# A change to a kernel

A Trainium2 kernel in raw Bass. Each change is traced through the code before it is run; then its result is given, and at the end why.

## The inputs

From the reference program:

~~~python
kernel_name = 'mk_seq_postln_d1_jaxref_r4_5f6fe2'
~~~

The reference program's inputs, by name, type and shape:

~~~text
L0_attn_x: float32 [2, 2048, 256]
L0_attn_Wq: float32 [256, 1024]
L0_attn_Wk: float32 [256, 1024]
L0_attn_Wv: float32 [256, 1024]
L0_attn_Wproj: float32 [1024, 256]
L0_attn_q_rms_w: float32 [64]
L0_attn_k_rms_w: float32 [64]
L0_attn_omega: float32 [16]
L0_attn_u: float32 [16, 64]
L0_ffn_w1_w: float32 [1024, 256]
L0_ffn_w1_s: float32 [1024]
L0_ffn_w2_w: float32 [1024, 256]
L0_ffn_w2_s: float32 [1024]
L0_ffn_h1_w: float32 [1024, 1024]
L0_ffn_h1_s: float32 [1024]
L0_ffn_h2_w: float32 [1024, 1024]
L0_ffn_h2_s: float32 [1024]
L0_ffn_w3_w: float32 [256, 1024]
L0_ffn_w3_s: float32 [256]
~~~

## The kernel

This version passes the check below. Parts that the changes do not touch are left out, as marked.

~~~python
import concourse.bass as bass
from concourse import mybir
from contextlib import ExitStack
F32 = mybir.dt.float32
F32R = mybir.dt.float32r
I32 = mybir.dt.int32
ACT = mybir.ActivationFunctionType
ALU = mybir.AluOpType
AX = mybir.AxisListType
B, T, C = 2, 2048, 256
H, D = 16, 64
HID = 1024
P = 128
TT = T // P
KC = C // P
QB = 512
NQB = T // QB
TQ = QB // P
# ... lines 19 to 21 left out
CV = CB + 2
WCOLS = CV + 2 * D
NBIAS = 4
R_BIAS, R_SHIFT = D, 96
VCOLS = D + 2
HEADS = B * H
PAIRS = HEADS // 2
UNITS = [(qb, kt) for qb in range(NQB) for kt in range(TQ * (qb + 1))]
# ... lines 30 to 35 stand in the diff
HT = TT // 2
NXT = TT // 2
NTURN = NQB
SQ = 32
# ... lines 40 to 44 left out
def maxes_to(qb):
    return sum(1 for qt, _ in MAXES if qt // TQ <= qb)
def mode_of(v):
    qb, kt = UNITS[v]
    if kt - TQ * qb >= TQ // 2:
        return "F"
    return "F" if kt < TQ * qb and kt % TQ == TQ - 1 else "P"
MODES = [mode_of(v) for v in range(NU)]
# ... lines 53 to 58 stand in the diff
        extra.append((when, len(extra), step))
    for j in range(NXT):
        if j < 2:
            at(-9.5 + 0.01 * j, "x in", 0, j)
        at(-9.0 + 0.01 * j, "x", 0, j)
        at(H - 2.50 + 0.07 * j, "x in", 1, j)
        at(H - 2.38 + 0.07 * j, "x", 1, j)
    for p in range(PAIRS):
# ... lines 67 to 81 left out
        for s in range(2):
            n = 2 * p + s
            first = t0 - 0.66 if s == 0 else t0 + 0.015
# ... lines 85 to 88 left out
            for i, when in enumerate(turns):
                at(when, "turn", n, i)
            start, end = (turns[0] + 0.13, t0 + 0.24) if s == 0 else (t0 + 0.27, t0 + 1.08)
            for v, (qt, kc) in enumerate(MAXES):
                qb = qt // TQ
                when = max(start + (end - start) * v / (NM - 1), turns[qb] + 0.13)
                at(when, "max", n, v)
# ... lines 96 to 101 stand in the diff
        while extra and extra[0][0] <= until:
            step = extra.pop(0)[2]
            steps.append(step)
# ... lines 105 to 107 left out
    length = [min(TQ, TQ * (qb + 1) - kt) for qb, kt in UNITS]
    for u in range(HEADS * NU + LAG_LO):
# ... lines 110 to 126 left out
        last = u - LAG
        if last >= 0 and last < HEADS * NU:
            n, v = divmod(last, NU)
            qb, kt = UNITS[v]
            if kt == TQ * (qb + 1) - 1:
                steps.append(("take", n, qb))
                if qb == 0 and n:
                    steps.append(("sums", n - 1))
# ... lines 135 to 144 stand in the diff
            return ctx.enter_context(nc.sbuf_tensor(name, shape, dt))
        def pb(name):
# ... lines 147 to 164 stand in the diff
        x_rows = [sb(f"x_rows{i}", [P, 2, C]) for i in range(2)]
        k_split = [sb(f"k_split{i}", [P, T], F32R) for i in range(2)]
        k_ext = [sb(f"k_ext{i}", [P, T], F32R) for i in range(2)]
        q_ext = [sb(f"q_ext{i}", [P, T], F32R) for i in range(2)]
        q_max = [sb(f"q_max{i}", [P, T], F32R) for i in range(2)]
        q_twice = [sb(f"q_twice{i}", [P, QB], F32R) for i in range(Q_RING)]
        bias = [sb(f"bias{i}", [P, TT, NQB]) for i in range(2)]
        away = sb("away", [P, TT, NQB])
        key_no = sb("key_no", [P, TT])
# ... lines 174 to 181 stand in the diff
        gx, ge, gs, gp_sum = (sb(f"gate_{i}", [P, 2, TT]) for i in ("x", "e", "s", "sum"))
        c_all = sb("c_all", [P, 2, TT])
        bias_in = sb("bias_in", [P, 2, 2, 2, TT], F32R)
        bias_out = sb("bias_out", [P, P])
        kq_hi = [sb(f"kq_hi{i}", [P, QB], F32R) for i in range(2)]
        kq_lo = [sb(f"kq_lo{i}", [P, QB], F32R) for i in range(2)]
        maxes = sb("maxes", [P, TT, NQB])
# ... lines 189 to 207 left out
        ps_v = [pb(f"ps_v{i}") for i in range(2)]
# ... lines 209 to 226 left out
        pj_full = sem("pj_full")
        pj_raw = sem("pj_raw")
        pj_free = sem("pj_free")
        ss_done = sem("ss_done")
        root = sem("root")
# ... lines 232 to 235 left out
        v_done = sem("v_done")
        bias_done = sem("bias_done")
        tr_full = sem("tr_full")
# ... lines 239 to 253 left out
        lo_by = {"P": sem("lo_by_gp"), "D": sem("lo_by_dve")}
        pv_hi = sem("pv_hi")
        pv_lo = sem("pv_lo")
        y_done = sem("y_done")
# ... lines 258 to 264 stand in the diff
        GATE = 3 + 2 * GATE_PARTS
        ROOT = 3 + 3 * (ROOT_PARTS - 1)
        def units_before(n, qb):
# ... lines 268 to 317 left out
        def _(sp):
# ... lines 319 to 323 left out
            for step in steps:
# ... lines 325 to 369 left out
                if step[0] == "twice":
                    n, qb = step[1:]
                    s, grp = n % 2, n * NQB + qb
                    cols = slice(qb * QB, (qb + 1) * QB)
                    turned(sp, n, qb)
                    if grp >= Q_RING:
                        sp.wait_ge(st_full, units_before(*divmod(grp - Q_RING, NQB)))
                    for half_rows in (slice(0, D), slice(D, P)):
                        sp.dma_start(q_twice[grp % Q_RING][half_rows, :].bitcast(F32),
                                     q_max[s][0:D, cols].bitcast(F32)).then_inc(q_dup[grp % Q_RING], 16)
                if step[0] == "shift":
                    n, qb = step[1:]
                    grp = n * NQB + qb
                    sp.wait_ge(shifted, grp + 1)
                    for a in range(P // SQ):
                        row = q_ext[n % 2][R_SHIFT:R_SHIFT + 1, qb * QB:(qb + 1) * QB].bitcast(F32).rearrange("o (t p) -> o t p", t=TQ)
                        sp.dma_start(row[:, :, a * SQ:(a + 1) * SQ], shift_rows[grp % 2][a * SQ:a * SQ + TQ, :]).then_inc(row_in[grp % 2], 16)
                if step[0] == "take":
# ... lines 388 to 394 stand in the diff
                        sp.wait_ge(y_out_done[i], 16 * NQB // 2 * (n + 1))
                    sp.dma_start(sums[:, n % 2, :], yt_dram[n, D, :].rearrange("(p t) -> p t", p=P)).then_inc(sums_in[n % 2], 16)
                if step[0] == "sums out":
# ... lines 398 to 405 stand in the diff
            def link(ins):
                made[0] += 1
                ins.then_inc(s_cg, 1)
                gp.wait_ge(s_cg, made[0])
            link(nc.gpsimd.memset(ident[:], 0.0))
            link(nc.gpsimd.affine_select(out=ident[:], in_=ident[:], compare_op=ALU.not_equal, fill=1.0, base=0,
                                        pattern=[[-1, P]], channel_multiplier=1))
# ... lines 413 to 421 left out
            link(nc.gpsimd.affine_select(out=mask_f, in_=mask_f, compare_op=ALU.is_ge, fill=NEG,
                                        base=0, pattern=[[1, P]], channel_multiplier=-1))
            link(nc.gpsimd.affine_select(out=mask_row[:, QB - P:QB], in_=mask_row[:, QB - P:QB], compare_op=ALU.is_ge, fill=NEG,
                                        base=0, pattern=[[-1, P]], channel_multiplier=1))
# ... lines 426 to 443 left out
            for step in steps:
                if step[0] == "weights":
# ... lines 446 to 452 left out
                    for k in range(KC):
                        gp.wait_ge(w_first, KC * p + k + 1)
                        nc.gpsimd.tensor_tensor(w_lo[:, k, :], w_in[:, k, :], w_hi[:, k, :].bitcast(F32), ALU.subtract).then_inc(w_done, 1)
                if step[0] == "values in":
                    n, i = step[1:]
                    s, rows = n % 2, slice(i % 2 * HT, (i % 2 + 1) * HT)
                    v = raw[:, :, CV + s * D:CV + (s + 1) * D]
                    if i == 0:
                        gp.wait_ge(pj_free, TT * (n // 2 + 1))
                        if n >= 2:
                            gp.wait_ge(pv_hi, NU * (n - 1))
                            gp.wait_ge(pv_lo, count_of("PD", NU * (n - 1)))
                    if i < 2:
                        nc.gpsimd.tensor_tensor(v_main[s][:, rows, 0:D], v[:, rows, :], one[:, 0:1].unsqueeze(2).broadcast_to([P, HT, D]), ALU.mult).then_inc(v_hi, 1)
                    elif i < 4:
                        gp.wait_ge(v_hi, 2 * n + i - 1)
                        nc.gpsimd.tensor_tensor(v_rest[s][:, rows, 0:D], v[:, rows, :], v_main[s][:, rows, 0:D].bitcast(F32), ALU.subtract).then_inc(v_done, 1)
                    else:
                        nc.gpsimd.tensor_tensor(v_full[s][:, :, :, 0:D], v.rearrange("p (g t) d -> p g t d", t=TQ)[:, :, TQ // 2:, :],
                                                one[:, 0:1].unsqueeze(2).unsqueeze(3).broadcast_to([P, NQB, TQ // 2, D]), ALU.mult).then_inc(v_done, 1)
                if step[0] == "values":
# ... lines 474 to 479 stand in the diff
            def softplus_start():
                act.wait_ge(s_cv, 7)
                nc.scalar.activation(ge[:, 0, :], gs[:, 0, :], ACT.Exp).then_inc(s_ce, 1)
            for step in steps:
                if step[0] == "x":
# ... lines 485 to 488 left out
                    nc.scalar.activation(xt_hi[:, :, j * 2 * P:(j + 1) * 2 * P],
                                         bank[:].rearrange("p (k t) -> p k t", k=KC), ACT.Copy).then_inc(xt_first, 1)
                    if i == NXT - 1:
                        softplus_start()
                if step[0] == "project":
                    p, t = step[1:]
                    act.wait_ge(pj_full, TT * p + t + 1)
# ... lines 496 to 539 left out
        def _(dve):
# ... lines 541 to 605 left out
            for step in steps:
# ... lines 607 to 719 left out
                if step[0] == "most":
                    n, qb = step[1:]
                    dve.wait_ge(mx_free, NM * n + maxes_to(qb))
                    grp = n * NQB + qb
                    if grp >= 2:
                        dve.wait_ge(shifted, grp - 1)
                    nc.vector.tensor_reduce(neg_max[grp % 2][:, 0:TQ], maxes[:, qb * TQ:(qb + 1) * TQ, 0:qb + 1],
                                            AX.X, ALU.max, negate=True).then_inc(nm_done, 1)
                if step[0] == "shift":
                    n, qb = step[1:]
                    grp = n * NQB + qb
                    dve.wait_ge(nm_done, grp + 1)
                    if grp >= 2:
                        dve.wait_ge(row_in[grp % 2], 16 * (P // SQ) * (grp // 2))
                    nc.vector.transpose(shift_rows[grp % 2][:], neg_max[grp % 2][:].bitcast(F32)).then_inc(shifted, 1)
# ... lines 735 to 738 left out
                if step[0] == "take":
                    n, qb = step[1:]
                    grp = n * NQB + qb
                    dve.wait_ge(pv_hi, units_before(n, qb))
# ... lines 743 to 749 stand in the diff
                    nc.vector.reciprocal(sums[:, n % 2, :], sums[:, n % 2, :]).then_inc(sums_done, 1)
        @block.tensor
        def _(pe):
            pe.wait_ge(s_cg, IDENT_MADE)
            for step in steps:
                if step[0] == "x":
# ... lines 756 to 758 left out
                    if b == 0:
                        pe.wait_ge(xb_in[j // 4], 16)
                        rows = x_first[j // 4][:, j % 4, :, :]
                    else:
                        pe.wait_ge(xr_in[j % 2], 16 * (j // 2 + 1))
                        rows = x_rows[j % 2][:]
                    if b == 1 and j == 0:
                        pe.wait_ge(pj_free, TT * (PAIRS // B))
# ... lines 767 to 770 left out
                    for k in range(KC):
                        for t in range(2):
                            last = nc.tensor.transpose(bank[:, (2 * k + t) * P:(2 * k + t + 1) * P],
# ... lines 774 to 811 left out
                if step[0] == "scores":
# ... lines 813 to 830 left out
                    if diag:
                        last = nc.tensor.matmul(ps_s[u_ % 2][:, off:off + P], ident_r[:], mask_kq[:], start=False, stop=True)
                    last.then_inc(st_full, 1)
                if step[0] == "values":
# ... lines 835 to 837 left out
                    grp = n * NQB + qb
# ... lines 839 to 842 left out
                    if kt == 0 and grp >= 2:
                        pe.wait_ge(y_done, grp - 1)
                    if MODES[v] == "F":
                        pe.wait_ge(ex_done, u_ + 1)
                        nc.tensor.matmul(bank[0:VCOLS, off:QB], v_full[s][:, kt // TQ, kt % TQ - TQ // 2, :], e_all[:, u_ % E_RING, off:QB],
                                         start=False, stop=kt == TQ * (qb + 1) - 1, skip_group_check=True).then_inc(pv_hi, 1)
# ... lines 849 to 855 left out
                if step[0] == "values rest":
                    n, v = step[1:]
                    u_, s = NU * n + v, n % 2
                    qb, kt = UNITS[v]
                    off = max(0, kt - TQ * qb) * P
                    i = count_of("PD", u_)
# ... lines 862 to 872 stand in the diff
def split_sum(nc, out, pairs):
    terms = [(a, c) for (ah, al), (ch, cl) in pairs for a, c in ((ah, ch), (ah, cl), (al, ch))]
    for i, (a, c) in enumerate(terms):
        last = nc.tensor.matmul(out, a, c, start=i == 0, stop=i == len(terms) - 1)
    return last
def stage_target(item, half, table):
    hi, lo, row, narrow = table[item]
    if narrow:
# ... lines 881 to 887 stand in the diff
            return ctx.enter_context(nc.sbuf_tensor(name, shape, dt))
        def pb(name):
# ... lines 890 to 927 stand in the diff
        y_scaled = sem("up_y_scaled")
        yhi_done = sem("up_yhi_done")
# ... lines 930 to 936 stand in the diff
        ln_done = sem("up_ln_done")
        x1_out = sem("up_x1_out")
        xt_full = sem("up_xt_full")
        xt_hi = sem("up_xt_hi")
# ... lines 941 to 945 left out
        lo_done = sem("up_lo_done")
        l2_full = sem("up_l2_full")
        gelu_done = sem("up_gelu_done")
# ... lines 949 to 956 stand in the diff
        def over_blocks(eng, first_x, body):
            first_x(0)
            body(0, True, True)
# ... lines 960 to 975 stand in the diff
            for j in range(2):
                head = i * NTOK // T * H + 2 * c + j
                sp.dma_start(y_in[j * D:(j + 1) * D, m % YR, :], yt_dram[head, 0:D, tok]).then_inc(y_load[m % YR], 16)
                sp.dma_start(r_in[j * D:(j + 1) * D, m % 2, :], recip_dram[head, tok].partition_broadcast(D)).then_inc(y_load[m % YR], 16)
        def store_x1(sp, i):
            rows = x1_dram[bass.ds(i * NTOK, NTOK), :].rearrange("(t p) c -> p t c", p=P)
            sp.wait_ge(xt_full, 2 * (i + 1))
            sp.dma_start(rows, x_tok[:]).then_inc(x1_out, 16)
        def sp_body(i, more, first):
            sp = nc.sync
            if more:
                load_x(sp, i + 1)
                for c in range(OC - 1):
                    load_y(sp, i + 1, c)
            for o in range(OC):
                if more and o == 1:
                    load_y(sp, i + 1, OC - 1)
                if more and o == TURN:
                    store_x1(sp, i + 1)
                sp.wait_ge(gelu_done, 2 + OC * i + o + 1)
# ... lines 996 to 1041 stand in the diff
            for s in stored:
                act.sem_inc(s, 1)
            def weights(r):
                act.wait_ge(wt_full, r + 1)
                out = stage_target(r // 2, r % 2, table)[0]
# ... lines 1047 to 1063 stand in the diff
                    nc.scalar.activation(x_hi[:, :, 2 * e * P:2 * (e + 1) * P],
                                         ps_t[e][:].rearrange("p (k t) -> p k t", k=KC), ACT.Copy).then_inc(xt_hi, 1)
            def body(i, more, first):
                for o in range(OC):
                    if first:
                        weights(FIRST + 2 * o)
                        weights(FIRST + 2 * o + 1)
                    act.wait_ge(l1_full, OC * i + o + 1)
                    if o == 0:
                        act.wait_ge(par, 48)
                        act.wait_ge(wp_done, 2)
                    nc.scalar.activation(silu[:, o % 2, :], ps_1[o % 2][:], ACT.Silu, scale=scale[:, 0, o:o + 1]).then_inc(silu_done, 1)
                    act.wait_ge(l1_free, 2 + OC * i + o + 1)
                    nc.scalar.activation(p_hi[:, o, :], prod[:, o % 2, :], ACT.Copy).then_inc(hi_done, 1)
                    if more and o >= OC - 2:
                        split_y(i + 1, o - (OC - 2))
                for o in range(OC):
# ... lines 1081 to 1084 left out
                        turn_x(i + 1)
                    act.wait_ge(l2_full, OC * i + o + 1)
                    act.wait_ge(stored[o % AR], 1 + 16 * ((OC // AR) * i + o // AR))
                    nc.scalar.activation(gelu[:, o % AR, :], ps_h[o % 2][:], ACT.Gelu, scale=scale[:, 2, o:o + 1]).then_inc(gelu_done, 1)
# ... lines 1089 to 1096 stand in the diff
        def _(dve):
            dve.sem_inc(xt_free, 2)
            dve.sem_inc(l1_free, 2)
            dve.sem_inc(lo_done, 2)
            def weights(r):
                dve.wait_ge(wt_hi, r + 1)
                hi, lo = stage_target(r // 2, r % 2, table)
                src = ps_t[r % 2][:].rearrange("p (o k c) -> p o k c", o=2, k=2) if table[r // 2][3] \
                    else ps_t[r % 2][:].rearrange("p (k c) -> p k c", k=4)
                nc.vector.tensor_tensor(lo, src, hi.bitcast(F32), ALU.subtract).then_inc(wt_free, 1)
# ... lines 1107 to 1113 stand in the diff
                for e in range(2):
                    tok = slice(2 * e, 2 * (e + 1))
                    nc.vector.tensor_tensor(x_tok[:, tok, :], ps_1[e][:].rearrange("p (t c) -> p t c", t=2), x_tok[:, tok, :],
                                            ALU.add).then_inc(sum_done, 1)
                dve.wait_ge(sum_done, 2 * (i + 1))
                for t in range(NT):
                    last = nc.vector.bn_stats(stats[:, t, :], x_tok[:, t, :])
                last.then_inc(bn_done, 1)
                dve.wait_ge(bn_done, 2 * i + 1)
                nc.vector.memset(rs[:, 0, :], 1.0)
                for t in range(NT):
                    last = nc.vector.bn_aggr(mean_var[:, t, :], stats[:, t, :])
                last.then_inc(bn_done, 1)
# ... lines 1127 to 1129 left out
                for t in range(NT):
                    last = nc.vector.tensor_scalar(x_tok[:, t, :], x_tok[:, t, :], mean_var[:, t, 0:1], rs[:, 1, t:t + 1],
                                                   ALU.subtract, ALU.mult)
                last.then_inc(ln_done, 1)
            for k in range(2):
# ... lines 1135 to 1143 stand in the diff
                    cut = slice(2 * e * P, 2 * (e + 1) * P)
                    nc.vector.tensor_tensor(x_lo[:, :, cut], ps_t[e][:].rearrange("p (k t) -> p k t", k=KC),
                                            x_hi[:, :, cut].bitcast(F32), ALU.subtract).then_inc(xt_free, 1)
            def body(i, more, first):
                for o in range(OC):
                    if first:
# ... lines 1150 to 1153 left out
                    nc.vector.scalar_tensor_tensor(prod[:, o % 2, :], ps_2[o % 2][:], scale[:, 1, o:o + 1], silu[:, o % 2, :],
                                                   ALU.mult, ALU.mult).then_inc(l1_free, 1)
                    dve.wait_ge(hi_done, OC * i + o + 1)
                    nc.vector.tensor_tensor(p_lo[:, o, :], prod[:, o % 2, :], p_hi[:, o, :].bitcast(F32), ALU.subtract).then_inc(lo_done, 1)
                if more:
                    first_x(i + 1)
# ... lines 1160 to 1171 stand in the diff
                    pe.wait_ge(wt_free, r - 1)
                for q in range(4):
# ... lines 1174 to 1182 stand in the diff
                if c == 0:
                    pe.wait_ge(wp_done, 2)
                    pe.wait_ge(l1_free, 2 + OC * i)
                for t in range(NT):
                    out = ps_1[t // 2][:, t % 2 * C:(t % 2 + 1) * C]
                    tok = slice(t * P, (t + 1) * P)
                    for j, (y, w) in enumerate(((y_hi, wp_hi), (y_hi, wp_lo), (y_lo, wp_hi))):
                        last = nc.tensor.matmul(out, y[:, m % 2, tok], w[:, c, :], start=c == 0 and t % 2 == 0 and j == 0,
                                                stop=c == OC - 1 and j == 2, skip_group_check=True)
                last.then_inc(y_used, 1)
            def turn_x(i):
                pe.wait_ge(ln_done, i + 1)
                for e in range(2):
                    pe.wait_ge(xt_free, 2 * i + e + 1)
                    for k in range(KC):
                        for t in range(2):
                            last = nc.tensor.transpose(ps_t[e][:, (2 * k + t) * P:(2 * k + t + 1) * P],
                                                       x_tok[:, 2 * e + t, k * P:(k + 1) * P], ident[:])
                    last.then_inc(xt_full, 1)
            def body(i, more, first):
                for o in range(OC):
# ... lines 1204 to 1211 left out
                    split_sum(nc, ps_2[o % 2][:], [((w2_hi[:, k, col], w2_lo[:, k, col]), (x_hi[:, k, :], x_lo[:, k, :]))
                                                   for k in range(KC)]).then_inc(l1_full, 1)
                if first:
                    pe.wait_ge(wt_free, NW)
                for o in range(OC):
# ... lines 1217 to 1223 left out
                    for k in range(OC):
                        if o == 0:
                            pe.wait_ge(lo_done, 2 + OC * i + k + 1)
                        for j, (w, p) in enumerate(((h1_hi, p_hi), (h1_lo, p_hi), (h1_hi, p_lo))):
                            last = nc.tensor.matmul(ps_h[o % 2][:], w[:, k, col], p[:, k, :], start=k == 0 and j == 0,
                                                    stop=k == OC - 1 and j == 2)
# ... lines 1230 to 1236 stand in the diff
    ctx = ExitStack()
    with ctx:
        def sb(name, shape, dt=F32):
            return ctx.enter_context(nc.sbuf_tensor(name, shape, dt))
        def pb(name):
            return ctx.enter_context(nc.psum_tensor(name, [P, 512], F32))
        def sem(name):
            return ctx.enter_context(nc.semaphore(name))
        ident = sb("dn_ident", [P, P])
        stage = [sb(f"dn_stage{i}", [P, 8 * P]) for i in range(2)]
        h2_hi, h2_lo = sb("h2_hi", [P, OC, HID], F32R), sb("h2_lo", [P, OC, HID], F32R)
        w3_hi, w3_lo = sb("w3_hi", [P, OC, C], F32R), sb("w3_lo", [P, OC, C], F32R)
        scale = sb("dn_scale", [P, OC])
# ... lines 1250 to 1252 left out
        gelu = sb("dn_gelu", [P, 2, NTOK])
        b_hi, b_lo = sb("b_hi", [P, OC, NTOK], F32R), sb("b_lo", [P, OC, NTOK], F32R)
        x_tok = sb("dn_x", [P, NT, C])
# ... lines 1256 to 1259 left out
        power = sb("dn_power", [P, NT])
# ... lines 1261 to 1263 left out
        par = sem("dn_par")
        made = sem("dn_made")
        staged = [sem(f"dn_staged{i}") for i in range(2)]
        wt_full = sem("dn_wt_full")
        wt_hi = sem("dn_wt_hi")
        wt_free = sem("dn_wt_free")
        a_load = sem("dn_a_load")
        x_load = sem("dn_x_load")
# ... lines 1272 to 1286 left out
        rows = [(h2_w, slice(i * P, (i + 1) * P)) for i in range(OC)] + [(w3_w, slice(i * P, (i + 1) * P)) for i in range(KC)]
        NW = 2 * len(table)
        def over_blocks(eng, split_a, body):
            split_a(0)
            body(0, True, True)
            for i in range(1, NBLK - 1):
                body(i, True, False)
            body(NBLK - 1, False, False)
# ... lines 1295 to 1335 left out
            def weights(r):
                act.wait_ge(wt_full, r + 1)
                nc.scalar.activation(stage_target(r // 2, r % 2, table)[0], ps_t[r % 2][:].rearrange("p (k c) -> p k c", k=4),
                                     ACT.Copy).then_inc(wt_hi, 1)
# ... lines 1340 to 1369 left out
            def weights(r):
                dve.wait_ge(wt_hi, r + 1)
                hi, lo = stage_target(r // 2, r % 2, table)
                nc.vector.tensor_tensor(lo, ps_t[r % 2][:].rearrange("p (k c) -> p k c", k=4), hi.bitcast(F32),
                                        ALU.subtract).then_inc(wt_free, 1)
# ... lines 1375 to 1416 left out
        def _(pe):
# ... lines 1418 to 1420 left out
            def weights(r):
                pe.wait_ge(staged[(r // 2) % 2], 16 * (r // 4 + 1))
                if r >= 2:
                    pe.wait_ge(wt_free, r - 1)
                for q in range(4):
                    last = nc.tensor.transpose(ps_t[r % 2][:, q * P:(q + 1) * P],
                                               stage[(r // 2) % 2][:, (4 * (r % 2) + q) * P:(4 * (r % 2) + q + 1) * P], ident[:])
                last.then_inc(wt_full, 1)
            for r in range(2):
                weights(r)
            def body(i, more, first):
                for o in range(OC):
# ... lines 1433 to 1438 left out
                    for k in range(OC):
                        if o == 0:
                            pe.wait_ge(alo_done, 1 + OC * i + k + 1)
                        for j, (w, p) in enumerate(((h2_hi, a_hi), (h2_lo, a_hi), (h2_hi, a_lo))):
                            last = nc.tensor.matmul(ps_h[o % 2][:], w[:, k, col], p[:, k, :], start=k == 0 and j == 0,
                                                    stop=k == OC - 1 and j == 2)
                    last.then_inc(l3_full, 1)
                if first:
                    pe.wait_ge(wt_free, NW)
                for t in range(NT):
                    tok = slice(t * P, (t + 1) * P)
                    pe.wait_ge(l4_free, 2 + NT * i + t - 1)
                    for k in range(OC):
                        if t == 0:
                            pe.wait_ge(blo_done, 2 + OC * i + k + 1)
                        for j, (p, w) in enumerate(((b_hi, w3_hi), (b_hi, w3_lo), (b_lo, w3_hi))):
                            last = nc.tensor.matmul(ps_o[t % 2][:, 0:C], p[:, k, tok], w[:, k, :], start=k == 0 and j == 0,
                                                    stop=k == OC - 1 and j == 2)
                    last.then_inc(l4_full, 1)
            over_blocks(pe, lambda i: None, body)
def program(nc, a, out):
    yt = nc.dram_tensor("yt", (B * H, D + 1, T), F32, kind="Internal").ap()
    recip = nc.dram_tensor("recip_sums", (B * H, T), F32, kind="Internal").ap()
# ... lines 1462 to 1471 stand in the diff
          "L0_attn_u": (H, D), "L0_ffn_w1_w": (HID, C), "L0_ffn_w1_s": (HID,), "L0_ffn_w2_w": (HID, C),
          "L0_ffn_w2_s": (HID,), "L0_ffn_h1_w": (HID, HID), "L0_ffn_h1_s": (HID,), "L0_ffn_h2_w": (HID, HID),
          "L0_ffn_h2_s": (HID,), "L0_ffn_w3_w": (C, HID), "L0_ffn_w3_s": (C,)}
# ... lines 1475 to 1481 left out
    for name, shape in SHAPES.items():
# ... lines 1483 to 1489 left out
~~~

## The check

Each version is built for the chip and then run in the instruction-level simulator with its race detector on. The run must end, and the outputs must be finite and agree with the reference within bounds. A version can fail by a data race, a semaphore race, a deadlock, NaN or inf, wrong values, a read of memory that it has not written, or a refusal by the build. The simulator fills memory that was never written with NaN and refuses most reads of bytes that still belong to an earlier tile.

## Change 1, to the kernel above

~~~diff
--- before.py
+++ after.py
@@ -30,6 +30,12 @@
 MAXES = [(qt, kc) for qt in range(TT) for kc in range(qt // TQ + 1)]
 NU, NM = len(UNITS), len(MAXES)
 LAG, LAG_LO = 2, 4
+NTOK = 512
+NBLK = B * T // NTOK
+OC = HID // P
+NT = NTOK // P
+STAGES = 4
+STAGE = 8 * P
 IDENT_MADE = 2
 GP_CONSTANTS = 8 + H + 5 + 14
 E_RING, HI_RING, LO_RING, Q_RING = 3, 4, 3, 3
@@ -53,6 +59,38 @@
 def count_of(modes, u):
     n, v = divmod(u, NU)
     return n * sum(m in modes for m in MODES) + sum(m in modes for m in MODES[:v])
+class Kept:
+    def __init__(self, nc, ctx):
+        def sem(name):
+            return ctx.enter_context(nc.semaphore(name))
+        def room(*uses):
+            for n, use in enumerate(uses):
+                with ExitStack() as short:
+                    stack = ctx if n == len(uses) - 1 else short
+                    yield [stack.enter_context(nc.sbuf_tensor(name, shape, dt)) for name, shape, dt in use]
+        (self.ident, self.sums), = room([("ident", [P, P], F32), ("sums", [P, 2, TT], F32)])
+        stage = [(f"up_stage{i}", [P, 8 * P], F32) for i in range(STAGES)]
+        first, late, (self.xt_hi, self.xt_lo) = room(
+            [*stage, ("up_y_first", [P, OC, NTOK], F32)],
+            [("up_stages", [P, STAGES, 8 * P], F32), ("p_lo", [P, OC, NTOK], F32R)],
+            [("xt_hi", [P, KC, T], F32R), ("xt_lo", [P, KC, T], F32R)])
+        *self.stage, self.y_first = first
+        self.p_lo = late[-1]
+        (self.r_first, self.x_tok, self.r_in), (self.gelu, self.x_hi, self.x_lo), (self.raw,) = room(
+            [("up_r_first", [P, OC, NTOK], F32), ("x_tok", [P, NT, C], F32), ("r_in", [P, 2, NTOK], F32)],
+            [("gelu", [P, AR, NTOK], F32), ("x_hi", [P, KC, NTOK], F32R), ("x_lo", [P, KC, NTOK], F32R)],
+            [("raw", [P, TT, WCOLS], F32)])
+        (self.wp_in,), (self.silu, self.prod), (self.sq,) = room(
+            [("wp_in", [P, OC, C], F32)],
+            [("silu", [P, 2, NTOK], F32), ("prod", [P, 2, NTOK], F32)],
+            [("sq", [P, 2 * TQ, 4 * D], F32)])
+        (self.y_hi,), (self.y_out,) = room([("y_hi", [P, 2, NTOK], F32R)], [("y_out", [P, 2, QB], F32)])
+        self.staged = [sem(f"up_staged{i}") for i in range(STAGES)]
+        self.wp_load = sem("up_wp_load")
+        self.x_load = sem("up_x_load")
+        self.first_load = sem("up_first_load")
+        self.first_scaled = sem("up_first_scaled")
+        self.y_out_done = [sem(f"y_out_done{i}") for i in range(2)]
 def attention_steps():
     extra = []
     def at(when, *step):
@@ -96,6 +134,14 @@
                 if v + 1 == maxes_to(qb):
                     at(when + 0.001, "most", n, qb)
                     at(when + 0.002, "shift", n, qb)
+    for i in range(STAGES):
+        at(HEADS - 3.0 + 0.1 * i, "stage", i)
+    at(HEADS - 2.55, "out weights")
+    for c in range(OC):
+        at(HEADS - 2.4 + 0.1 * c, "first y", c)
+        at(HEADS - 1.4 + 0.1 * c, "first r", c)
+        at(HEADS - 0.36 + 0.03 * c, "first scale", c)
+    at(HEADS - 0.5, "first x")
     extra.sort()
     steps, done, twice, turned = [], 0, 0, set()
     def extras(until):
@@ -135,10 +181,9 @@
                 if qb == 1 and n:
                     steps.append(("sums out", n - 1))
         extras(done / sum(length))
-    steps += [("sums", HEADS - 1), ("sums out", HEADS - 1)]
     assert not extra
     return steps
-def attention(nc, x, wq, wk, wv, q_rms_w, k_rms_w, omega, u, yt_dram, recip_dram, rows_dram):
+def attention(nc, x, wq, wk, wv, q_rms_w, k_rms_w, omega, u, yt_dram, recip_dram, rows_dram, kept, w1_w, w2_w, wproj):
     ctx = ExitStack()
     with ctx:
         def sb(name, shape, dt=F32):
@@ -147,18 +192,15 @@
             return ctx.enter_context(nc.psum_tensor(name, [P, 512], F32))
         def sem(name):
             return ctx.enter_context(nc.semaphore(name))
-        ident = sb("ident", [P, P])
+        ident, raw, sq, y_out, sums = kept.ident, kept.raw, kept.sq, kept.y_out, kept.sums
         ident_r = sb("ident_r", [P, P], F32R)
         mask_kq = sb("mask_kq", [P, P], F32R)
         mask_row = sb("mask_row", [P, QB], mybir.dt.bfloat16)
-        xt_hi = sb("xt_hi", [P, KC, T], F32R)
-        xt_lo = sb("xt_lo", [P, KC, T], F32R)
+        xt_hi, xt_lo = kept.xt_hi, kept.xt_lo
         w_in = sb("w_in", [P, KC, WCOLS])
         w_hi = sb("w_hi", [P, KC, WCOLS], F32R)
         w_lo = sb("w_lo", [P, KC, WCOLS], F32R)
         wg = sb("wg", [P, KC, H])
-        raw = sb("raw", [P, TT, WCOLS])
-        sq = sb("sq", [P, 2 * TQ, 4 * D])
         v_main = [sb(f"v_main{i}", [P, TT, VCOLS], F32R) for i in range(2)]
         v_rest = [sb(f"v_rest{i}", [P, TT, VCOLS], F32R) for i in range(2)]
         v_full = [sb(f"v_full{i}", [P, NQB, TQ // 2, VCOLS]) for i in range(2)]
@@ -174,8 +216,6 @@
         e_all = sb("e_all", [P, E_RING, QB])
         e_hi = sb("e_hi", [P, HI_RING, QB], F32R)
         e_lo = sb("e_lo", [P, LO_RING, QB], F32R)
-        y_out = sb("y_out", [D + 1, 2, QB])
-        sums = sb("sums", [P, 2, TT])
         sumsq = sb("sumsq", [P, 4, TT])
         mean_sq = sb("mean_sq", [P, 4, TT])
         newton = sb("newton", [P, 4, TT])
@@ -258,7 +298,7 @@
         sums_in = [sem(f"sums_in{i}") for i in range(2)]
         sums_done = sem("sums_done")
         sums_out = [sem(f"sums_out{i}") for i in range(2)]
-        y_out_done = [sem(f"y_out_done{i}") for i in range(2)]
+        y_out_done = kept.y_out_done
         steps = attention_steps()
         works = [s for s in steps if s[0] in ("project", "turn") or s[0] == "root" and s[2] == 0 or s[0] == "x" and s[1] == 1]
         work_no = {step: i for i, step in enumerate(works)}
@@ -388,7 +428,7 @@
                     n, qb = step[1:]
                     grp = n * NQB + qb
                     sp.wait_ge(y_done, grp + 1)
-                    sp.dma_start(yt_dram[n, :, qb * QB:(qb + 1) * QB], y_out[:, grp % 2, :]).then_inc(y_out_done[grp % 2], 16)
+                    sp.dma_start(yt_dram[n, :, qb * QB:(qb + 1) * QB], y_out[0:D + 1, grp % 2, :]).then_inc(y_out_done[grp % 2], 16)
                 if step[0] == "sums":
                     n = step[1]
                     for i in range(2):
@@ -398,8 +438,32 @@
                     n = step[1]
                     sp.wait_ge(sums_done, n + 1)
                     sp.dma_start(recip_dram[n, :].rearrange("(p t) -> p t", p=P), sums[:, n % 2, :]).then_inc(sums_out[n % 2], 16)
-            for i in range(2):
-                sp.wait_ge(sums_out[i], 16 * HEADS // 2)
+                if step[0] == "stage":
+                    i = step[1]
+                    if i == 0:
+                        sp.wait_ge(pj_full, TT * PAIRS)
+                    w, cut = weight_rows(w1_w, w2_w, None)[i]
+                    sp.dma_start(kept.stage[i][:].rearrange("p (r c) -> p r c", c=C), w[cut, :].rearrange("(r p) c -> p r c", p=P)).then_inc(kept.staged[i], 16)
+                if step[0] == "out weights":
+                    sp.wait_ge(ss_done, NQB * PAIRS)
+                    sp.dma_start(kept.wp_in[:], wproj.rearrange("(k p) c -> p k c", p=P)).then_inc(kept.wp_load, 16)
+                if step[0] == "first y":
+                    c = step[1]
+                    for j in range(2):
+                        sp.dma_start(kept.y_first[j * D:(j + 1) * D, c, :], yt_dram[2 * c + j, 0:D, 0:NTOK]).then_inc(kept.first_load, 16)
+                if step[0] == "first r":
+                    c = step[1]
+                    if c == 0:
+                        sp.wait_ge(tr_full, NTURN * HEADS)
+                        sp.wait_ge(v_done, 3 * HEADS)
+                        for i in range(2):
+                            sp.wait_ge(sums_out[i], 16 * H // 2)
+                    for j in range(2):
+                        sp.dma_start(kept.r_first[j * D:(j + 1) * D, c, :], recip_dram[2 * c + j, 0:NTOK].partition_broadcast(D)).then_inc(kept.first_load, 16)
+                if step[0] == "first x":
+                    sp.dma_start(kept.x_tok[:], x[0:NTOK, :].rearrange("(t p) c -> p t c", p=P)).then_inc(kept.x_load, 16)
+            sp.wait_ge(sums_out[0], 16 * HEADS // 2)
+            sp.wait_ge(sums_out[1], 16 * (HEADS // 2 - 1))
         @block.gpsimd
         def _(gp):
             made = [0]
@@ -474,6 +538,11 @@
                     n, v = step[1:]
                     if MODES[v] == "P":
                         take_rest(gp, nc.gpsimd, n, v)
+                if step[0] == "first scale":
+                    c = step[1]
+                    if c == 0:
+                        gp.wait_ge(kept.first_load, 16 * 4 * OC)
+                    nc.gpsimd.tensor_tensor(kept.y_first[:, c, :], kept.y_first[:, c, :], kept.r_first[:, c, :], ALU.mult).then_inc(kept.first_scaled, 1)
         @block.scalar
         def _(act):
             nc.scalar.preload_act_table(ACT.Exp)
@@ -743,7 +812,7 @@
                     dve.wait_ge(pv_lo, count_of("PD", units_before(n, qb)))
                     if grp >= 2:
                         dve.wait_ge(y_out_done[grp % 2], 16 * (grp // 2))
-                    nc.vector.tensor_copy(y_out[:, grp % 2, :], ps_v[grp % 2][0:D + 1, :]).then_inc(y_done, 1)
+                    nc.vector.tensor_copy(y_out[0:D + 1, grp % 2, :], ps_v[grp % 2][0:D + 1, :]).then_inc(y_done, 1)
                 if step[0] == "sums out":
                     n = step[1]
                     dve.wait_ge(sums_in[n % 2], 16 * (n // 2 + 1))
@@ -862,11 +931,6 @@
                     rest_taken(pe, u_)
                     nc.tensor.matmul(ps_v[(n * NQB + qb) % 2][0:VCOLS, off:QB], v_main[s][:, kt, :], e_lo[:, i % LO_RING, off:QB],
                                      start=False, stop=kt - TQ * qb == TQ // 2 - 1, skip_group_check=True).then_inc(pv_lo, 1)
-NTOK = 512
-NBLK = B * T // NTOK
-OC = HID // P
-NT = NTOK // P
-STAGES = 4
 AR = 4
 YR = 3
 TURN = 6
@@ -881,7 +945,10 @@
         cut = slice((row + 2 * half) * P, (row + 2 * half + 2) * P)
         return [w[:, :, cut].rearrange("p k (o c) -> p o k c", o=2) for w in (hi, lo)]
     return [w[:, 4 * half:4 * half + 4, row * P:(row + 1) * P] for w in (hi, lo)]
-def ffn_up(nc, yt_dram, recip_dram, x, wproj, x1_dram, w1_w, w1_s, w2_w, w2_s, h1_w, h1_s, a_dram):
+def weight_rows(w1_w, w2_w, h1_w):
+    return [(w, slice(4 * i * P, 4 * (i + 1) * P)) for w in (w1_w, w2_w) for i in range(2)] \
+        + [(h1_w, slice(i * P, (i + 1) * P)) for i in range(OC)]
+def ffn_up(nc, yt_dram, recip_dram, x, x1_dram, w1_w, w1_s, w2_w, w2_s, h1_w, h1_s, a_dram, kept):
     ctx = ExitStack()
     with ctx:
         def sb(name, shape, dt=F32):
@@ -890,38 +957,31 @@
             return ctx.enter_context(nc.psum_tensor(name, [P, 512], F32))
         def sem(name):
             return ctx.enter_context(nc.semaphore(name))
-        ident = sb("up_ident", [P, P])
-        stage = [sb(f"up_stage{i}", [P, 8 * P]) for i in range(STAGES)]
+        ident, stage, x_tok = kept.ident, kept.stage, kept.x_tok
         w1_hi, w1_lo = sb("w1_hi", [P, KC, HID], F32R), sb("w1_lo", [P, KC, HID], F32R)
         w2_hi, w2_lo = sb("w2_hi", [P, KC, HID], F32R), sb("w2_lo", [P, KC, HID], F32R)
         h1_hi, h1_lo = sb("h1_hi", [P, OC, HID], F32R), sb("h1_lo", [P, OC, HID], F32R)
         scale = sb("up_scale", [P, 3, OC])
-        x_tok = sb("x_tok", [P, NT, C])
         stats = sb("up_stats", [P, NT, 6])
         mean_var = sb("up_mean_var", [P, NT, 2])
         rs = sb("up_rs", [P, 2, NT])
         power = sb("up_power", [P, NT])
-        x_hi, x_lo = sb("x_hi", [P, KC, NTOK], F32R), sb("x_lo", [P, KC, NTOK], F32R)
-        silu = sb("silu", [P, 2, NTOK])
-        prod = sb("prod", [P, 2, NTOK])
-        p_hi, p_lo = sb("p_hi", [P, OC, NTOK], F32R), sb("p_lo", [P, OC, NTOK], F32R)
-        gelu = sb("gelu", [P, AR, NTOK])
+        p_hi, p_lo = sb("p_hi", [P, OC, NTOK], F32R), kept.p_lo
         wp_hi, wp_lo = sb("wp_hi", [P, OC, C], F32R), sb("wp_lo", [P, OC, C], F32R)
         y_in = sb("y_in", [P, YR, NTOK])
-        r_in = sb("r_in", [P, 2, NTOK])
-        y_hi, y_lo = sb("y_hi", [P, 2, NTOK], F32R), sb("y_lo", [P, 2, NTOK], F32R)
-        wp_in = [t[:].rearrange("p a (k c) -> p (a k) c", c=C) for t in (silu, prod)]
+        y_hi, y_lo = kept.y_hi, sb("y_lo", [P, 2, NTOK], F32R)
+        gelu, x_hi, x_lo, r_in, silu, prod = kept.gelu, kept.x_hi, kept.x_lo, kept.r_in, kept.silu, kept.prod
+        wp_in = [kept.wp_in[:, 4 * k:4 * (k + 1), :] for k in range(2)]
         ps_t = [pb(f"up_t{i}") for i in range(2)]
         ps_1 = [pb(f"up_1{i}") for i in range(2)]
         ps_2 = [pb(f"up_2{i}") for i in range(2)]
         ps_h = [pb(f"up_h{i}") for i in range(2)]
         par = sem("up_par")
         made = sem("up_made")
-        staged = [sem(f"up_staged{i}") for i in range(STAGES)]
+        staged, wp_load, x_load = kept.staged, kept.wp_load, kept.x_load
         wt_full = sem("up_wt_full")
         wt_hi = sem("up_wt_hi")
         wt_free = sem("up_wt_free")
-        wp_load = sem("up_wp_load")
         wp_first = sem("up_wp_first")
         wp_done = sem("up_wp_done")
         y_load = [sem(f"up_y_load{i}") for i in range(YR)]
@@ -930,7 +990,9 @@
         ylo_done = sem("up_ylo_done")
         y_used = sem("up_y_used")
         sum_done = sem("up_sum_done")
-        x_load = sem("up_x_load")
+        sums_in = sem("up_sums_in")
+        sums_done = sem("up_sums_done")
+        sums_out = sem("up_sums_out")
         bn_done = sem("up_bn_done")
         var_done = sem("up_var_done")
         rs_done = sem("up_rs_done")
@@ -949,8 +1011,7 @@
         stored = [sem(f"up_stored{i}") for i in range(AR)]
         table = [(w1_hi, w1_lo, 4 * i, True) for i in range(2)] + [(w2_hi, w2_lo, 4 * i, True) for i in range(2)] \
             + [(h1_hi, h1_lo, i, False) for i in range(OC)]
-        rows = [(w, slice(4 * i * P, 4 * (i + 1) * P)) for w in (w1_w, w2_w) for i in range(2)] \
-            + [(h1_w, slice(i * P, (i + 1) * P)) for i in range(OC)]
+        rows = weight_rows(w1_w, w2_w, h1_w)
         NW = 2 * len(table)
         FIRST = 8
         assert NW == FIRST + 2 * OC
@@ -960,16 +1021,19 @@
             for i in range(1, NBLK - 1):
                 body(i, True, False)
             body(NBLK - 1, False, False)
+        def y_scaled_in(i, c):
+            return kept.y_first[:, c, :] if i == 0 else y_in[:, (OC * (i - 1) + c) % YR, :]
         block = ctx.enter_context(nc.Block())
         def load_x(sp, i):
             rows = x[i * NTOK:(i + 1) * NTOK, :].rearrange("(t p) c -> p t c", p=P)
-            if i > 0:
-                sp.wait_ge(x1_out, 16 * i)
+            sp.wait_ge(x1_out, 16 * i)
             sp.dma_start(x_tok[:], rows).then_inc(x_load, 16)
         def load_y(sp, i, c):
-            m = OC * i + c
+            m = OC * (i - 1) + c
+            if i == NBLK // B and c == 0:
+                sp.wait_ge(sums_out, 16)
             if m >= YR:
-                sp.wait_ge(ylo_done, m + 1 - YR)
+                sp.wait_ge(ylo_done, OC + m + 1 - YR)
             if m >= 2:
                 sp.wait_ge(y_scaled, m - 1)
             tok = slice(i * NTOK % T, i * NTOK % T + NTOK)
@@ -996,46 +1060,40 @@
                 sp.dma_start(a_dram[o * P:(o + 1) * P, bass.ds(i * NTOK, NTOK)], gelu[:, o % AR, :]).then_inc(stored[o % AR], 16)
         @block.sync
         def _(sp):
-            for k in range(2):
-                sp.dma_start(wp_in[k], wproj[4 * k * P:4 * (k + 1) * P, :].rearrange("(k p) c -> p k c", p=P)).then_inc(wp_load, 16)
             for i, s in enumerate((w1_s, w2_s, h1_s)):
                 sp.dma_start(scale[:, i, :], s.rearrange("(o p) -> p o", p=P), allow_slow_non_contiguous=True).then_inc(par, 16)
-            for i, (w, cut) in enumerate(rows):
-                if i == STAGES:
-                    for c in range(YR):
-                        load_y(sp, 0, c)
-                    load_x(sp, 0)
-                if i == 2 * STAGES:
-                    for c in range(YR, OC):
-                        load_y(sp, 0, c)
-                if i >= STAGES:
-                    sp.wait_ge(wt_full, 2 * (i - STAGES + 1))
+            for i in range(2):
+                sp.wait_ge(kept.y_out_done[i], 16 * NQB // 2 * HEADS)
+            last = HEADS - 1
+            sp.dma_start(kept.sums[:, last % 2, :], yt_dram[last, D, :].rearrange("(p t) -> p t", p=P)).then_inc(sums_in, 16)
+            for i in range(STAGES, len(rows)):
+                w, cut = rows[i]
+                sp.wait_ge(wt_full, 2 * (i - STAGES + 1))
                 sp.dma_start(stage[i % STAGES][:].rearrange("p (r c) -> p r c", c=w.shape[1]),
                              w[cut, :].rearrange("(r p) c -> p r c", p=P)).then_inc(staged[i % STAGES], 16)
+                if i == 2 * STAGES - 1:
+                    sp.wait_ge(sums_done, 1)
+                    sp.dma_start(recip_dram[last, :].rearrange("(p t) -> p t", p=P), kept.sums[:, last % 2, :]).then_inc(sums_out, 16)
             over_blocks(sp, lambda i: store_x1(sp, i), sp_body)
             sp.wait_ge(x1_out, 16 * NBLK)
             for s in stored:
                 sp.wait_ge(s, 1 + 16 * (OC // AR) * NBLK)
         @block.gpsimd
         def _(gp):
-            nc.gpsimd.memset(ident[:], 0.0).then_inc(made, 1)
+            nc.gpsimd.memset(power[:], -0.5).then_inc(made, 1)
             gp.wait_ge(made, 1)
-            nc.gpsimd.affine_select(out=ident[:], in_=ident[:], compare_op=ALU.not_equal, fill=1.0, base=0,
-                                    pattern=[[-1, P]], channel_multiplier=1).then_inc(made, 1)
-            nc.gpsimd.memset(power[:], -0.5).then_inc(made, 1)
-            gp.wait_ge(made, 3)
             def root(i):
                 gp.wait_ge(var_done, i + 1)
                 nc.gpsimd.tensor_tensor(rs[:, 1, :], rs[:, 0, :], power[:], ALU.pow).then_inc(rs_done, 1)
             def first_x(i):
-                for m in range(OC * i, OC * (i + 1)):
+                for m in range(OC * (i - 1), OC * i):
                     gp.wait_ge(y_load[m % YR], 64 * (m // YR + 1))
                     nc.gpsimd.tensor_tensor(y_in[:, m % YR, :], y_in[:, m % YR, :], r_in[:, m % 2, :], ALU.mult).then_inc(y_scaled, 1)
                 root(i)
             def body(i, more, first):
                 if more:
                     first_x(i + 1)
-            over_blocks(gp, first_x, body)
+            over_blocks(gp, root, body)
         @block.scalar
         def _(act):
             act.sem_inc(gelu_done, 2)
@@ -1047,17 +1105,18 @@
                 src = ps_t[r % 2][:].rearrange("p (o k c) -> p o k c", o=2, k=2) if table[r // 2][3] \
                     else ps_t[r % 2][:].rearrange("p (k c) -> p k c", k=4)
                 nc.scalar.activation(out, src, ACT.Copy).then_inc(wt_hi, 1)
-            act.wait_ge(wp_load, 32)
+            act.wait_ge(wp_load, 16)
             for k in range(2):
                 nc.scalar.activation(wp_hi[:, 4 * k:4 * (k + 1), :], wp_in[k], ACT.Copy).then_inc(wp_first, 1)
-            for r in range(FIRST):
-                weights(r)
             def split_y(i, c):
                 m = OC * i + c
-                act.wait_ge(y_scaled, m + 1)
+                if i == 0:
+                    act.wait_ge(kept.first_scaled, c + 1)
+                else:
+                    act.wait_ge(y_scaled, m + 1 - OC)
                 if m >= 2:
                     act.wait_ge(y_used, m - 1)
-                nc.scalar.activation(y_hi[:, m % 2, :], y_in[:, m % YR, :], ACT.Copy).then_inc(yhi_done, 1)
+                nc.scalar.activation(y_hi[:, m % 2, :], y_scaled_in(i, c), ACT.Copy).then_inc(yhi_done, 1)
             def turn_x(i):
                 for e in range(2):
                     act.wait_ge(xt_full, 2 * i + e + 1)
@@ -1089,8 +1148,12 @@
                 if more:
                     nc.scalar.preload_act_table(ACT.Silu)
             def first_x(i):
+                for k in range(2):
+                    act.wait_ge(kept.y_out_done[k], 16 * NQB // 2 * HEADS)
                 for c in range(OC):
                     split_y(i, c)
+                    weights(c)
+                nc.scalar.preload_act_table(ACT.Silu)
                 turn_x(i)
             over_blocks(act, first_x, body)
         @block.vector
@@ -1107,7 +1170,7 @@
             def split_y(i, c):
                 m = OC * i + c
                 dve.wait_ge(yhi_done, m + 1)
-                nc.vector.tensor_tensor(y_lo[:, m % 2, :], y_in[:, m % YR, :], y_hi[:, m % 2, :].bitcast(F32), ALU.subtract).then_inc(ylo_done, 1)
+                nc.vector.tensor_tensor(y_lo[:, m % 2, :], y_scaled_in(i, c), y_hi[:, m % 2, :].bitcast(F32), ALU.subtract).then_inc(ylo_done, 1)
             def normalise_x(i):
                 dve.wait_ge(x_load, 16 * (i + 1))
                 dve.wait_ge(y_used, OC * (i + 1))
@@ -1135,9 +1198,6 @@
                 dve.wait_ge(wp_first, k + 1)
                 nc.vector.tensor_tensor(wp_lo[:, 4 * k:4 * (k + 1), :], wp_in[k], wp_hi[:, 4 * k:4 * (k + 1), :].bitcast(F32),
                                         ALU.subtract).then_inc(wp_done, 1)
-            for r in range(FIRST):
-                weights(r)
-            dve.wait_ge(par, 48)
             def turn_x(i):
                 for e in range(2):
                     dve.wait_ge(xt_hi, 2 * i + e + 1)
@@ -1160,12 +1220,17 @@
             def first_x(i):
                 for c in range(OC):
                     split_y(i, c)
+                    if i == 0:
+                        weights(c)
                 normalise_x(i)
                 turn_x(i)
+                if i == 0:
+                    dve.wait_ge(sums_in, 16)
+                    nc.vector.reciprocal(kept.sums[:, (HEADS - 1) % 2, :], kept.sums[:, (HEADS - 1) % 2, :]).then_inc(sums_done, 1)
+                    dve.wait_ge(par, 48)
             over_blocks(dve, first_x, body)
         @block.tensor
         def _(pe):
-            pe.wait_ge(made, 2)
             def weights(r):
                 pe.wait_ge(staged[(r // 2) % STAGES], 16 * (r // 2 // STAGES + 1))
                 if r >= 2:
@@ -1174,9 +1239,6 @@
                     last = nc.tensor.transpose(ps_t[r % 2][:, q * P:(q + 1) * P],
                                                stage[(r // 2) % STAGES][:, (4 * (r % 2) + q) * P:(4 * (r % 2) + q + 1) * P], ident[:])
                 last.then_inc(wt_full, 1)
-            for r in range(FIRST):
-                weights(r)
-            pe.wait_ge(wt_free, FIRST)
             def project_y(i, c):
                 m = OC * i + c
                 pe.wait_ge(ylo_done, m + 1)
@@ -1230,7 +1292,9 @@
                     last.then_inc(l2_full, 1)
             def first_x(i):
                 for c in range(OC):
+                    weights(c)
                     project_y(i, c)
+                pe.wait_ge(wt_free, FIRST)
                 turn_x(i)
             over_blocks(pe, first_x, body)
 def ffn_down(nc, a_dram, x1_dram, h2_w, h2_s, w3_w, w3_s, out):
@@ -1462,10 +1526,12 @@
     rows = nc.dram_tensor("bias_rows", (NBIAS, 2 * TT, P // SQ, SQ), F32, kind="Internal").ap()
     x1 = nc.dram_tensor("x1", (B * T, C), F32, kind="Internal").ap()
     hidden = nc.dram_tensor("hidden", (HID, B * T), F32, kind="Internal").ap()
-    attention(nc, a["L0_attn_x"], a["L0_attn_Wq"], a["L0_attn_Wk"], a["L0_attn_Wv"], a["L0_attn_q_rms_w"], a["L0_attn_k_rms_w"],
-              a["L0_attn_omega"], a["L0_attn_u"], yt, recip, rows)
-    ffn_up(nc, yt, recip, a["L0_attn_x"], a["L0_attn_Wproj"], x1, a["L0_ffn_w1_w"], a["L0_ffn_w1_s"], a["L0_ffn_w2_w"], a["L0_ffn_w2_s"],
-           a["L0_ffn_h1_w"], a["L0_ffn_h1_s"], hidden)
+    with ExitStack() as ctx:
+        kept = Kept(nc, ctx)
+        attention(nc, a["L0_attn_x"], a["L0_attn_Wq"], a["L0_attn_Wk"], a["L0_attn_Wv"], a["L0_attn_q_rms_w"], a["L0_attn_k_rms_w"],
+                  a["L0_attn_omega"], a["L0_attn_u"], yt, recip, rows, kept, a["L0_ffn_w1_w"], a["L0_ffn_w2_w"], a["L0_attn_Wproj"])
+        ffn_up(nc, yt, recip, a["L0_attn_x"], x1, a["L0_ffn_w1_w"], a["L0_ffn_w1_s"], a["L0_ffn_w2_w"], a["L0_ffn_w2_s"],
+               a["L0_ffn_h1_w"], a["L0_ffn_h1_s"], hidden, kept)
     ffn_down(nc, hidden, x1, a["L0_ffn_h2_w"], a["L0_ffn_h2_s"], a["L0_ffn_w3_w"], a["L0_ffn_w3_s"], out)
 SHAPES = {"L0_attn_x": (B * T, C), "L0_attn_Wq": (C, H * D), "L0_attn_Wk": (C, H * D), "L0_attn_Wv": (C, H * D),
           "L0_attn_Wproj": (H * D, C), "L0_attn_q_rms_w": (D,), "L0_attn_k_rms_w": (D,), "L0_attn_omega": (H,),
~~~

### Trace

1. The hunks in order.
 - Constants move up; `STAGE` joins them.
 - `Kept` creates shared SBUF tensors through `room` and eleven semaphores.
 - `attention_steps` gains "stage", "out weights", "first y", "first r", "first scale", "first x" and loses the tail "sums"/"sums out" of head 31.
 - `attention` takes `ident, raw, sq, y_out, sums, xt_hi, xt_lo, y_out_done` from `kept`; `y_out` grows to 128 partitions and is sliced `0:D + 1`.
 - SP gets the new DMAs and a smaller tail wait; GpSimd gets the scale product.
 - `ffn_up` drops its block-0 loads and `ident`, renumbers `load_y`, interleaves `weights(c)` with the split of y, and does head 31's reciprocal.
 - `program` wraps both in one `ExitStack`.

2. Does `room` give overlays of equal reach? Each use but the last sits on `short`, which closes when the generator resumes; unpacking exhausts it.
 - Room 2: stages 4·4096 plus `y_first` 16384 is 32768; `up_stages` plus `p_lo` is 32768; `xt_hi` plus `xt_lo` is 32768.
 - Room 3: `r_first` 16384, `x_tok` 4096, `r_in` 4096 is 24576. `gelu` 8192 plus `x_hi`, `x_lo` is 16384, all inside `r_first`. `raw` is 64·`WCOLS`. Lines 19 to 21 are left out; two heads of q, k and v plus the two columns before `CV` suggest 386, giving 24704.
 - Room 4: 8192 three times. Room 5: 4096 twice.
 The last use is the largest everywhere, with the `raw` width inferred.

3. Does `ffn_up` still fit? Kept: 512 + 128 + 32768 + 24704 + 8192 + 4096 = 70400. Own: `w1`, `w2` 32768; `h1` 65536; `p_hi` 16384; `wp` 16384; `y_in` 6144; `y_lo` 4096; small 272; sum 141584. Total 211984. The Trainium skill (SBUF) gives 224 − 16, about 208 KiB. It fits by about 800 bytes. The old `ffn_up` sums to 211728, so growth is 256. In `attention` the moved tensors keep their per-partition sizes.

4. Does "stage" overwrite `xt_hi` while projections read it? SP waits `pj_full >= TT * PAIRS` = 256, and the last project makes TT·15 + 15 + 1 = 256. `y_first` over `xt_lo` follows on SP (29.6 after 29.0). Whether SP stalls long enough there to starve another engine depends on project times in lines 67 to 81, left out; the printed turns of pair 15 begin near 29.34.

5. Is `sq` free for `wp_in`? The wait is `ss_done >= 64`; the increments are left out, and four per pair fits the name.

6. Is `raw` free for `r_first` and `x_tok`? `tr_full >= 128` covers 4 turns of 32 heads. `v_done >= 96` covers three GpSimd increments per head; i = 2 and 3 waited on `v_hi`, so i = 0 and 1 are covered too. The gate column's reader is left out. "first x" comes later on the same queue, behind the same waits.

7. Are the DRAM sources written? "first y" reads heads 0 to 15; SP already passed `y_out_done` in "sums" for each. "first r" waits `sums_out[i] >= 128`, eight heads per parity. Heads up to 28 and 29 may already have been issued on those semaphores, so could a later DMA fill the count? There is no direct wait between successive "sums out" DMAs of one parity. Yet out(n) waits `sums_done(n)`, which follows the full `sums_in(n)`. That load was issued on SP after out(n−2). The Trainium skill (DMA) says each engine's increment is a strongly ordered write landing after all that engine's earlier writes; both DMAs have 128 partitions outermost, so all 16 engines take part. Hence out(n−2) landed before out(n) was issued, and 128 means heads 0 to 15.

8. `first_load`: 16 y DMAs and 16 r DMAs at 16 each is 512 = 16·4·8. GpSimd waits for all of it, then multiplies SBUF by SBUF. The last "first scale" is at 31.64 + 0.21 = 31.85, below 32, so `assert not extra` holds.

9. Head 31. The tail waits are `sums_out[0]` 256 (16 even heads) and `sums_out[1]` 240 (15 odd ones). `ffn_up` SP waits both `y_out_done` to 16·4//2·32 = 1024; 128 groups split 64 per parity at 16 is 1024. It loads slot 1; DVE waits `sums_in`, inverts, increments `sums_done`; SP stores. `load_y(4, 0)` waits `sums_out >= 16` before any batch-1 reciprocal is read.

10. Can SP's wait on `sums_done` at i = 7 block DVE? It comes after row 7 is staged, at `wt_full` 8, reached by PE's `weights(0..7)`. DVE then needs `y_used` 8, `x_load` 16 (issued in attention), `root(0)`, and `turn_x(0)`. None needs a later SP instruction.

11. Interleaving, trip c = 0: PE `weights(0)`; ACT split, then its copy; DVE subtracts, then its weights; PE projects on `ylo_done` 1. Trip c = 4: PE waits `wt_free >= 3` (DVE r = 2), ACT waits `y_used >= 3` (project 2). Trip c = 7: `wt_free >= 6`, `y_used >= 6`, `ylo_done >= 8`. Every wait points to an earlier trip or to an earlier stage of the same trip, so no cycle. `ps_t` and `ps_1` are different banks, so a transpose cannot clear the projection's bits.

12. Renumbered ring. For i = 1, c = 0, m = 0: `y_load[0]` 64, `y_scaled` 1, ACT waits 8 + 1 − 8 = 1. For m = 3: `ylo_done >= 8 + 3 + 1 − 3` = 9, the split of m = 0. Last m = 55: slot 1, `ylo_done >= 61`, `y_scaled >= 54`, matching m = 52 and 53. `x_load` begins at 16 and reaches 16·8.

13. Overlay hazards in `ffn_up`. ACT writes `y_hi` only after both `y_out_done` reach 1024. `p_lo` over `y_first`: DVE's own last read is covered by its wait for `y_used` 8, behind PE's `ylo_done` 8, and ACT's is covered by `yhi_done`. `x_hi` and `gelu` over `r_first`: ACT waited `first_scaled` 8; DVE's `x_lo` follows `up_xt_hi`. `silu` over `wp_in`: ACT waits `wp_done >= 2`.

14. Removed waits. `pe.wait_ge(made, 2)` guarded a local ident; `ident` now comes from attention, where PE waited `IDENT_MADE`. `made` 1 still covers `power`. `par` 48 moves to the end of DVE's `first_x(0)`, ahead of the first `scale` read. `wt_free` 8 precedes PE's `turn_x`, which reuses `ps_t`. ACT waits one DMA on `wp_load`, 16.

15. Weighing. No printed line yields a fault. The riskiest new access is `r_first` landing over `raw`, closed by `tr_full` and `v_done` before "first r"; next is `y_hi` over `y_out`, closed by `y_out_done`. What remains is unseen: project and turn times against SP's new blocking waits (a hang), the gate's read of `raw`, and the margin of about 800 bytes. The forecast is that it will pass.

Verdict before the run: it passes the check (chance of passing: 66 in 100).

### Result

The version passed the check. It also gave the right result on a Trainium2 chip.

## Why change 1 passed

A near version failed with a data race:

~~~text
RaceCondition: Single-core race (core 0)
READ(up_power) without proper synchronization with prior op WRITE(up_power) which is Pool instruction #1114, but this READ is only synchronized with Pool instructions through #1113.
Prior Instruction I-36752 :  PL Memset out=[dt.float32@up_power_set:[[4, 128], [1, 4]]] mode=Const constant=3204448256 
Current Instruction I-36754 :  PL TensorTensor wait:S[up_var_done]>=1 out=[dt.float32@up_rs_set+4:[[8, 128], [1, 4]]] in=[dt.float32@up_rs_set:[[8, 128], [1, 4]], dt.float32@up_power_set:[[4, 128], [1, 4]]] op=AluOpType.pow  update:S[up_rs_done]++1
~~~

From that version to this one:

~~~diff
--- before.py
+++ after.py
@@ -978,4 +978,5 @@
         ps_h = [pb(f"up_h{i}") for i in range(2)]
         par = sem("up_par")
+        made = sem("up_made")
         staged, wp_load, x_load = kept.staged, kept.wp_load, kept.x_load
         wt_full = sem("up_wt_full")
@@ -1080,5 +1081,6 @@
         @block.gpsimd
         def _(gp):
-            nc.gpsimd.memset(power[:], -0.5)
+            nc.gpsimd.memset(power[:], -0.5).then_inc(made, 1)
+            gp.wait_ge(made, 1)
             def root(i):
                 gp.wait_ge(var_done, i + 1)
~~~

Removing `ffn_up`'s own identity also removes most of its GpSimd setup. The passing kernel made `ident` there, then `power`, and closed with `gp.wait_ge(made, 3)`, which protected `power`. Only `nc.gpsimd.memset(power[:], -0.5).then_inc(made, 1)` and `gp.wait_ge(made, 1)` remain, and the first `root(i)` reads `power` in the ALU.pow.

The near version drops the increment, the wait and the `made` semaphore. Its message names the pair: WRITE(up_power) by Pool #1114, I-36752, and the READ in I-36754, "only synchronized with Pool instructions through #1113". That read does wait, `S[up_var_done]>=1`, but `var_done` does not carry the memset's completion. Adding back the `made` lines is the whole difference, and this version passes.

The deciding rule, from the message: issue order on the Pool queue does not synchronise a later Pool read with an earlier Pool write. The Trainium skill (GPSIMD engine) warns that consecutive Pool instructions are not a barrier and asks for a wait where a different core wrote the partitions. Here the printed patterns span the same 128 partitions, so that cross-core case is not shown, and no chip run of the near version is given.

The other risky places, the overlays, are held by waits such as `tr_full` with `v_done`, and `y_out_done`.

The trace in hindsight. The forecast was right. Step 14 holds the near version's line: "`made` 1 still covers `power`", correct but brief; step 15 ranked `r_first` over `raw` as riskier.

Step 1 is false: "creates shared SBUF tensors through `room` and eleven semaphores". There are ten: four `staged`, `wp_load`, `x_load`, `first_load`, `first_scaled` and two `y_out_done`.

Step 2's `WCOLS` of 386, and so step 3's 211984 bytes and its margin, rest on left-out lines. So do step 4's 29.34 (`t0` is not printed), step 5's four `ss_done` increments per pair, and step 6's reader of the gate column.

The pass settles the doubts in the simulator: the build found room, SP's new waits caused no hang, and no race was reported on `raw`. The correct chip result is separate evidence.

To carry over. When a change deletes setup work whose semaphore count also covered a neighbouring Pool write, check that the surviving write is still covered by a wait or an explicit drain before a later Pool instruction reads it, because the wait on `var_done` did not cover it here.
